# A change to a kernel

A Trainium2 kernel in raw Bass. Each change is traced through the code before it is run; then its result is given, and at the end why.

## The inputs

From the reference program:

~~~python
kernel_name = 'mk_xattn_ffn_d4_seqx_r8_f6d955'
~~~

The reference program's inputs, by name, type and shape:

~~~text
x: float32 [4, 512, 128]
ctx_1024: float32 [4, 32, 128]
mask_Bx1xS2_if1: int32 [4, 1, 32]
mask_BxSxS2_if1: int32 [4, 512, 32]
L0_xattn_Wq: float32 [128, 128]
L0_xattn_Wk: float32 [128, 128]
L0_xattn_Wv: float32 [128, 128]
L0_xattn_Wo: float32 [128, 128]
L0_ffn_gate_w: float32 [128, 8]
L0_ffn_fc_w: float32 [8, 128, 512]
L0_ffn_proj_w: float32 [8, 512, 128]
L1_xattn_Wq: float32 [128, 128]
L1_xattn_bq: float32 [128]
L1_xattn_Wk: float32 [128, 128]
L1_xattn_bk: float32 [128]
L1_xattn_Wv: float32 [128, 128]
L1_xattn_bv: float32 [128]
L1_ffn_Wr: float32 [128, 8]
L1_ffn_br: float32 [8]
L1_ffn_W1: float32 [8, 128, 256]
L1_ffn_b1: float32 [8, 256]
L1_ffn_W2: float32 [8, 256, 128]
L1_ffn_b2: float32 [8, 128]
L2_xattn_Wq: float32 [128, 1024]
L2_xattn_Wkv: float32 [128, 2048]
L2_xattn_Wout: float32 [1024, 128]
L2_xattn_bout: float32 [128]
L2_ffn_w1: float32 [512, 128]
L2_ffn_conv_w: float32 [512, 1, 3]
L2_ffn_conv_b: float32 [512]
L2_ffn_w2: float32 [128, 512]
L3_xattn_Wq: float32 [128, 128]
L3_xattn_bq: float32 [128]
L3_xattn_Wk: float32 [128, 128]
L3_xattn_bk: float32 [128]
L3_xattn_Wv: float32 [128, 128]
L3_xattn_bv: float32 [128]
L3_xattn_Wo: float32 [128, 128]
L3_xattn_bo: float32 [128]
L3_ffn_w_gate: float32 [128, 8]
L3_ffn_w_gate_up: float32 [8, 128, 1024]
L3_ffn_w_down: float32 [8, 512, 128]
~~~

## The kernel

This version passes the check below. Parts that the changes do not touch are left out, as marked.

~~~python
from contextlib import ExitStack
import concourse.bass as bass
from concourse import mybir
F32 = mybir.dt.float32
F32R = mybir.dt.float32r
BF16 = mybir.dt.bfloat16
I32 = mybir.dt.int32
ACT = mybir.ActivationFunctionType
ALU = mybir.AluOpType
AX = mybir.AxisListType
P = 128
B, S, D = 4, 512, 128
K = 32
H = 16
DK = D // H
HK = H * K
# ... lines 17 to 21 left out
E, TOPK = 8, 2
# ... lines 23 to 58 left out
MOE = [
    dict(up=512, f=512, act=ACT.Gelu, bias=False),
    dict(up=256, f=256, act=ACT.Relu, bias=True),
    dict(up=1024, f=512, act=ACT.Silu, bias=False),
]
def build(nc, p0, p1, p3, cols, rows, bias, x, mask0, mask3, fc0, pj0, fc1, pj1, fc3, pj3,
          wkv, wq2, wout2, w1t, w2t, cw, out):
    ctx = ExitStack()
    with ctx:
# ... lines 68 to 80 left out
        bank = [ctx.enter_context(nc.psum_tensor(f"bank{i}", [P, 512], F32)) for i in range(8)]
# ... lines 82 to 129 left out
        bq1, bk1, bq3, bk3 = (col[:, i:i + 1] for i in range(4))
# ... lines 131 to 139 left out
        M1 = sb("M1", [P, B, K], F32)
        r1 = sb("r1", [P, B, K], F32)
        br_all = sb("br_all", [P, E], F32)
        V1 = sb("V1", [K, B, D], F32)
# ... lines 144 to 146 left out
        kT = sb("kT", [P, B, K], F32)
        with nc.sbuf_tensor("bias_rows", [P, E * D], BF16) as bias_rows:
            pass
        M = sb("M", [P, B, HK], F32)
# ... lines 151 to 206 left out
        with ExitStack() as attention_tiles:
# ... lines 208 to 212 left out
            XT = at("XT", [P, TILES, P], F32)
# ... lines 214 to 252 left out
        const_ready, pool_chain, dve_chain = (
            sem(n) for n in ("const_ready", "pool_chain", "dve_chain"))
# ... lines 255 to 268 left out
        ex_t, ex_xc, ex_w, ex_up, ex_act, ex_dn, ex_y = (
            sem(n) for n in ("ex_t", "ex_xc", "ex_w", "ex_up", "ex_act", "ex_dn", "ex_y"))
        stored = sem("stored")
        in_w1, in_w3, in_col, in_row, in_bias, in_rows, in_mask3, in_l2, in_ff2 = (
            sem(n) for n in ("in_w1", "in_w3", "in_col", "in_row", "in_bias", "in_rows", "in_mask3", "in_l2", "in_ff2"))
        s1_mm, s1_evac, s2_mm, s2_evac, s2_act, r_mm, r_evac = (
            sem(n) for n in ("s1_mm", "s1_evac", "s2_mm", "s2_evac", "s2_act", "r_mm", "r_evac"))
# ... lines 276 to 284 left out
        ex_mul = sem("ex_mul")
# ... lines 286 to 306 left out
        def _(sp):
# ... lines 308 to 312 left out
            sp.dma_start(bias_s[:, :], bias).then_inc(in_bias, 16)
            sp.dma_start(col[:, :], cols).then_inc(in_col, 16)
# ... lines 315 to 404 left out
        def _(pool):
            n = [0]
            def link(ins):
                n[0] += 1
                ins.then_inc(pool_chain, 1)
                pool.wait_ge(pool_chain, n[0])
# ... lines 411 to 420 left out
            pool.memset(first_bf[0:PARTS, :], 1.0)
            pool.memset(ones_f[:, :], 1.0)
            pool.memset(batch_mask[:, :], 1.0)
            pool.memset(late[:, :], 1.0)
            pool.memset(head_mask[:, :], 1.0)
            link(pool.memset(chunk_mask[:, :], 1.0))
            link(pool.affine_select(out=head_mask[:, :], in_=head_mask[:, :], compare_op=ALU.is_ge, fill=0.0,
                                    base=0, pattern=[[-DK, H]], channel_multiplier=1))
            link(pool.affine_select(out=head_mask[:, :], in_=head_mask[:, :], compare_op=ALU.is_ge, fill=0.0,
                                    base=DK - 1, pattern=[[DK, H]], channel_multiplier=-1))
            link(pool.affine_select(out=chunk_mask[:, :], in_=chunk_mask[:, :], compare_op=ALU.is_ge, fill=0.0,
                                    base=0, pattern=[[-K, HPC]], channel_multiplier=1))
            link(pool.affine_select(out=chunk_mask[:, :], in_=chunk_mask[:, :], compare_op=ALU.is_ge, fill=0.0,
                                    base=K - 1, pattern=[[K, HPC]], channel_multiplier=-1))
            link(pool.affine_select(out=before_bf[:, :], in_=ones_bf[:, :], compare_op=ALU.is_ge, fill=0.0,
                                    base=-1, pattern=[[1, P]], channel_multiplier=-1))
            bm = batch_mask[:, :].rearrange("p (b k) -> p b k", b=B)
            link(pool.affine_select(out=bm, in_=bm, compare_op=ALU.is_ge, fill=0.0,
                                    base=0, pattern=[[-K, B], [0, K]], channel_multiplier=1))
            link(pool.affine_select(out=bm, in_=bm, compare_op=ALU.is_ge, fill=0.0,
                                    base=K - 1, pattern=[[K, B], [0, K]], channel_multiplier=-1))
            link(pool.affine_select(out=late[:, :], in_=late[:, :], compare_op=ALU.is_ge, fill=0.0,
                                    base=-K, pattern=[[0, 1]], channel_multiplier=1))
            pool.iota(expert_i[:, :], [[-1, E]], base=E, channel_multiplier=0)
            pool.iota(token_i[:, :], [[TOPK * P, TILES]], base=0, channel_multiplier=TOPK)
            pool.iota(place_row_i[:, :], [[1, SLOTS]], base=E * TILES - USED, channel_multiplier=0).then_inc(const_ready, 1)
            pool.wait_ge(const_ready, 1)
            pool.tensor_copy(prefer[:, :], expert_i[:, :])
            pool.tensor_copy(ident_bf[:, :], ident[:, :])
            for scan in (cum_a[:, :], cum_b[:, :], ahead_a[:, :, :, :], ahead_b[:, :, :, :]):
                ins = pool.memset(scan, 0.0)
            link(ins)
            pool.sem_inc(const_ready, 1)
            def scatter(layer, group, tile, choice):
                pool.wait_ge(const_ready, 3)
                pool.wait_ge(routed, GROUPS * layer + (2 if group else 1))
                pool.indirect_dma_start(
                    out=xw_dram, out_offset=bass.IndirectOffsetOnAxis(ap=slot_i[:, choice, tile:tile + 1], axis=0),
                    in_=XW[:, tile, :], in_offset=None).then_inc(scattered[group], 16)
            def put(layer, t):
                s = t % RING
                pool.wait_ge(dest_ready, layer * SLOTS + t + 1)
                pool.wait_ge(ex_y, layer * SLOTS + t + 1)
                if t == 0 and layer:
                    pool.wait_ge(half_done, GROUPS * layer)
# ... lines 466 to 471 stand in the diff
                pool.wait_ge(routed, GROUPS * layer + 1)
                for tile in range(GT):
                    scatter(layer, 0, tile, 0)
                if layer == 1:
                    pool.wait_ge(a1_o, B)
                for tile in range(GT):
                    scatter(layer, 0, tile, 1)
                pool.wait_ge(scattered[0], 16 * MOVES * (layer + 1))
                pool.wait_ge(routed, GROUPS * layer + 2)
# ... lines 481 to 491 stand in the diff
                               in_=score_rows[:, :, :].rearrange("p b (h k) -> p (b h) k", h=H),
                               compare_op=ALU.not_equal, fill=1.0, base=-PARTS, pattern=[[0, B * H], [-1, K]],
                               channel_multiplier=1).then_inc(sel_ready, 1)
            pool.wait_ge(xn_ready, TILES)
            pool.tensor_copy(token_f[:, :], token_i[:, :])
            link(pool.tensor_copy(place_row[:, :], place_row_i[:, :]))
            link(pool.iota(number_i[:, 0:SEGMENTS], [[0, KINDS], [1, E]], base=0, channel_multiplier=0))
            pool.tensor_copy(value[:, 1, :], number_i[:, 0:SEGMENTS])
            link(pool.tensor_copy(expert_no[:, :], number_i[:, 0:SEGMENTS]))
            pool.tensor_scalar(home[:, :], expert_no[:, 0:E], float(TILES * P), None, ALU.mult)
            link(pool.tensor_scalar(tile_home[:, :], expert_no[:, :], float(TILES), -float(E * TILES - USED), ALU.mult, ALU.add))
            link(pool.iota(number_i[:, 0:1], [[0, 1]], base=0, channel_multiplier=1))
            pool.tensor_copy(place_no[:, :], number_i[:, 0:1])
            link(pool.memset(ends[:, 0, :], 0.0))
            pool.sem_inc(const_ready, 1)
            pool.wait_ge(s_mm, TILES)
            pool.memset(bias2[:, :, :].rearrange("p e d -> p (e d)").bitcast(F32), 0.0).then_inc(bias_clear, 1)
            experts(0)
            pool.wait_ge(ex_dn, SLOTS)
            pool.memset(cb[:, :].bitcast(F32), 0.0).then_inc(cb_clear, 1)
            experts(1)
            experts(2)
        @block.scalar
        def _(act):
            def evac_xt(n, batches=range(B)):
                for q in batches:
                    act.wait_ge(xt_mm, turn_of(n, q) + 1)
                    act.activation(XT[:, q * BT:(q + 1) * BT, :], bank[4 + q][:, :].rearrange("p (t c) -> p t c", c=P),
                                   ACT.Copy).then_inc(xt_ready, 1)
            def setup(i):
                for b in range(B):
                    act.wait_ge(setup_mm, i * (B + 2) + 2 + b)
                    act.activation(M[:, b, :], bank[1 + b % 2][:, :], ACT.Copy).then_inc(m_evac, 1)
            def attention(a):
                for s in range(TILES + 4):
                    if s < TILES:
                        act.wait_ge(s_sub, a * TILES + s + 1)
                        act.activation(PR[:, s % 2, :], PR[:, s % 2, :], ACT.Exp, scale=float(DK) ** -0.5).then_inc(s_exp, 1)
                    j = s - 1
                    if 0 <= j < TILES:
                        act.wait_ge(pt_mm, a * TILES + j + 1)
                        act.activation(PT[:, j % 2, :, :], bank[2 + j % 2][:, :].rearrange("p (c t) -> p c t", c=HC),
                                       ACT.Copy).then_inc(pt_ready, 1)
                    j = s - 3
# ... lines 536 to 541 stand in the diff
                act.activation(e2[:, :], de[:, :], ACT.Exp).then_inc(ex_ready, 1)
            def experts(layer):
                L = MOE[layer]
                f = L["f"]
                nc_f = f // P
                base = layer * SLOTS
                def x_copy(t, s):
                    act.wait_ge(ex_t, t + base + 1)
                    act.activation(xT[s][:, :], bank[4 + s][:, 0:P], ACT.Copy).then_inc(ex_xc, 1)
                def activate(t, s):
                    act.wait_ge(ex_up, t + base + 1)
                    dst = gb[s % 2] if L["up"] > L["f"] else hT[s]
                    act.activation(dst[:, 0:nc_f, :], bank[s % 2][:, 0:f].rearrange("p (c t) -> p c t", c=nc_f),
                                   L["act"]).then_inc(ex_act, 1)
                def y_copy(t, s, turn):
                    if layer or not isinstance(turn, int) or turn:
                        act.wait_ge(y_put[s], 16 * (layer * uses(SLOTS, s)) + 16 * turn)
                    act.wait_ge(ex_dn, t + base + 1)
                    act.activation(Y[:, s, :], bank[6 + s % 2][:, 0:D], ACT.Copy).then_inc(ex_y, 1)
                def step(i, u):
                    t = RING * i + u
                    x_copy(t + 3, (u + 1) % 2)
                    activate(t + 2, (u + 2) % RING)
                    y_copy(t, u, i)
                x_copy(0, 0)
                x_copy(1, 1)
                activate(0, 0)
                x_copy(2, 0)
                activate(1, 1)
                for u in range(RING):
                    step(0, u)
                with act.Fori(1, ROUNDS) as i:
                    for u in range(RING):
                        step(i, u)
                for u in range(STEPS % RING):
                    step(ROUNDS, u)
                activate(SLOTS - 1, (SLOTS - 1) % RING)
                for t in range(STEPS, SLOTS):
                    y_copy(t, t % RING, t // RING)
            def attention1(g):
                sc = PR[:, 0, g * GT * K:(g + 1) * GT * K]
                act.wait_ge(a1_sub, g + 1)
                act.activation(sc, sc, ACT.Exp, scale=float(D) ** -0.5).then_inc(a1_exp, 1)
                for b in range(g * GB, (g + 1) * GB):
                    act.wait_ge(a1_pt, b + 1)
                    act.activation(PT1[:, b * BT:(b + 1) * BT, :], bank[b % 4][0:K, :].rearrange("p (t c) -> p t c", t=BT),
                                   ACT.Copy).then_inc(a1_ptc, 1)
            def setup2():
                for i, dst in enumerate((kall, vall)):
                    act.wait_ge(s2_mm, i + 1)
                    for c in range(2):
                        act.activation(dst[:, c * 512:(c + 1) * 512], bank[4 + 2 * i + c][:, :], ACT.Copy).then_inc(s2_act, 1)
                act.wait_ge(s2_mm, 3)
                for c in range(2):
                    act.activation(vsum[:, c * 512:(c + 1) * 512], bank[4 + c][:, :], ACT.Copy).then_inc(s2_act, 1)
                act.wait_ge(s2_mm, 4)
                for c in range(2):
                    act.activation(attn2[:, c * 512:(c + 1) * 512], bank[6 + c][:, :], ACT.Copy, scale=1.0 / K).then_inc(s2_act, 1)
            def xattn2():
                act.wait_ge(x2_t, 1)
                act.activation(XL[:, :], bank[6][:, 0:B * K], ACT.Copy).then_inc(x2_xl, 1)
                act.wait_ge(x2_m, 1)
                act.activation(e16[:, :, :], e16[:, :, :], ACT.Exp).then_inc(x2_e, 1)
                for c in range(2):
                    act.wait_ge(x2_ot, c + 1)
                    act.activation(oT[:, c * 4:(c + 1) * 4, :],
                                   bank[2 + c][:, :].rearrange("p (c r) -> p c r", c=4), ACT.Copy).then_inc(x2_otc, 1)
                act.wait_ge(x2_y, 1)
                act.activation(XL[:, :], bank[4][:, 0:B * K], ACT.Copy).then_inc(x2_yc, 1)
            def ffn2():
                def x_high(b):
                    act.wait_ge(f2_xt, b + 1)
                    act.activation(xqh[:, b % 2, 1:S + 1], bank[6][:, :], ACT.Copy).then_inc(f2_xh, 1)
                def hidden(i):
                    act.wait_ge(f2_h, i + 1)
                    if i >= ZBUFS:
                        act.wait_ge(f2_zq, i - ZBUFS + 1)
                    act.activation(Z[:, i % ZBUFS, :], bank[i % 4][:, :], ACT.Silu).then_inc(f2_z, 1)
                def turned(i):
                    act.wait_ge(f2_qt, i + 1)
                    act.activation(zqT[:, i % 2, :, :], bank[4 + i % 2][:, 0:F2 // 2].bitcast(BF16)
                                   .rearrange("p (c t) -> p c t", c=F2C), ACT.Copy).then_inc(f2_qtc, 1)
                x_high(0)
                for p in range(TILES // 2 + 1):
                    if p % 2 == 0 and p // 2 + 1 < B:
                        x_high(p // 2 + 1)
                    if p < TILES // 2:
                        hidden(2 * p)
                        hidden(2 * p + 1)
                    if p:
                        turned(2 * p - 2)
                        turned(2 * p - 1)
            setup(0)
# ... lines 635 to 640 stand in the diff
            for g in range(GROUPS):
                batches = range(g * GB, (g + 1) * GB)
                if g == 0:
                    evac_xt(2, batches)
                attention1(g)
                evac_xt(3, batches)
                router(1 * GROUPS + g)
                if g == 0:
                    evac_xt(2, range(GB, B))
            experts(1)
            setup2()
            setup(1)
            xattn2()
            ffn2()
            evac_xt(4)
            attention(1)
            evac_xt(5)
            for g in range(GROUPS):
                router(2 * GROUPS + g)
            experts(2)
        @block.vector
        def _(dve):
            n = [0]
            def link(ins):
                n[0] += 1
                ins.then_inc(dve_chain, 1)
                dve.wait_ge(dve_chain, n[0])
            def ln_stats(tiles):
                for j, t in enumerate(tiles):
                    ins = dve.bn_stats(stats[:, j, :], X[:, t, :])
                link(ins)
            def ln_aggregate(tiles, first=0):
                for j in range(len(tiles)):
                    ins = dve.bn_aggr(mv[:, j, :], stats[:, first + j, :])
                link(ins)
            def ln_rstd(nt):
                v, a, b = var_eps[:, 0:nt], y_squared[:, 0:nt], minus_half_vyy[:, 0:nt]
                link(dve.tensor_scalar(v, mv[:, 0:nt, 1], EPS, None, ALU.add))
                link(dve.tensor_scalar(half_bits[:, 0:nt], v.bitcast(I32), 1, None, ALU.logical_shift_right))
                link(dve.tensor_scalar(seed_bits[:, 0:nt], half_bits[:, 0:nt], -1.0, RSQRT_SEED, ALU.mult, ALU.add))
                y = seed_bits[:, 0:nt].bitcast(F32)
                for k in range(3):
                    link(dve.tensor_tensor(a, y, y, ALU.mult))
                    link(dve.scalar_tensor_tensor(out=b, in0=v, scalar=-0.5, in1=a, op0=ALU.mult, op1=ALU.mult))
                    link(dve.scalar_tensor_tensor(out=rstd[:, 0:nt], in0=b, scalar=1.5, in1=y, op0=ALU.add, op1=ALU.mult))
# ... lines 686 to 715 left out
            def keys(i):
                dve.wait_ge(setup_mm, i * (B + 2) + 1)
                kps = bank[0][:, 0:P].rearrange("p (b k) -> p b k", b=B)
                if i == 0:
                    link(dve.tensor_copy(kT[:, :, :], kps))
                else:
                    link(dve.memset(bq_cols[:, :, :], 0.0))
                    dve.tensor_copy(bq_cols[:, :, :].rearrange("p a b -> p (a b)")[:, 0::B + 1], bq3.broadcast_to([P, B]))
                    link(dve.tensor_scalar(kT[:, :, :], kps, bk3, None, ALU.add))
                for b in range(B):
                    dve.tensor_tensor(kbd[:, b, :, :], kT[:, b, :].unsqueeze(1).broadcast_to([P, H, K]),
# ... lines 727 to 775 left out
            def choices(layer, g):
# ... lines 777 to 780 left out
                if layer == 1:
                    link(dve.tensor_tensor(lg[:, :, :], logits, br_all[:, :].unsqueeze(1).broadcast_to(flat), ALU.add))
# ... lines 783 to 883 left out
            def experts(layer, ups):
# ... lines 885 to 902 left out
                    dve.tensor_tensor(hT[s][:, :, :], gb[s % 2][:, :, :], bank[2 + s % 2][:, :].rearrange("p (c t) -> p c t", c=4),
                                      ALU.mult).then_inc(ex_mul, 1)
                dve.wait_ge(in_experts[layer], 16 * (len(ups) + 1) * E)
                for t in range(RING):
                    weights(t)
                shares(layer, 1)
                destinations(0)
                for t in range(SLOTS):
                    if layer == 2:
                        multiply(t)
                    if t + RING < SLOTS:
                        dve.wait_ge(ex_up, base + t + 1)
                        weights(t + RING)
                    if t + 1 < SLOTS:
                        destinations(t + 1)
                    if t == SLOTS - 3:
                        for i in range(PIECES // GROUPS):
                            add_results(layer, i)
                dve.sem_inc(half_done, 1)
            def add_results(layer, i):
                dve.wait_ge(y_loaded[i], 16 * (layer + 1))
                for c in range(TOPK):
                    for t in range(i * PT_TILES, (i + 1) * PT_TILES):
                        ins = dve.scalar_tensor_tensor(out=X[:, t, :], in0=YT[:, t, c * D:(c + 1) * D], scalar=gates[:, c, t:t + 1],
                                                       in1=X[:, t, :], op0=ALU.mult, op1=ALU.add)
                    link(ins)
                if layer == 2:
                    dve.sem_inc(out_ready, 1)
            def combine_second(layer, c):
                for i in range(PIECES // GROUPS, PIECES):
                    dve.wait_ge(y_loaded[i], 16 * (layer + 1))
                    for t in range(i * PT_TILES, (i + 1) * PT_TILES):
                        ins = dve.scalar_tensor_tensor(out=X[:, t, :], in0=YT[:, t, c * D:(c + 1) * D], scalar=gates[:, c, t:t + 1],
                                                       in1=X[:, t, :], op0=ALU.mult, op1=ALU.add)
                link(ins)
                if c == TOPK - 1:
                    dve.sem_inc(half_done, 1)
            def combine_pieces():
                for i in range(PIECES // GROUPS, PIECES):
                    dve.wait_ge(y_loaded[i], 16 * 3)
                    for t in range(i * PT_TILES, (i + 1) * PT_TILES):
                        dve.scalar_tensor_tensor(out=X[:, t, :], in0=YT[:, t, 0:D], scalar=gates[:, 0, t:t + 1],
                                                 in1=X[:, t, :], op0=ALU.mult, op1=ALU.add).then_inc(first_added, 1)
                    for t in range(i * PT_TILES, (i + 1) * PT_TILES):
                        dve.wait_ge(first_added, t - GT + 1)
# ... lines 948 to 969 stand in the diff
                                       r1[:, g * GB:(g + 1) * GB, :].unsqueeze(2).broadcast_to([P, GB, BT, K]), ALU.add))
                link(dve.tensor_reduce(top, pr, AX.X, ALU.max))
                dve.tensor_tensor(sc, pr, top.unsqueeze(2).broadcast_to([P, GT, K]), ALU.subtract).then_inc(a1_sub, 1)
                if g == 0:
                    weight_sums()
                dve.wait_ge(a1_exp, g + 1)
                link(dve.tensor_reduce(total, sc, AX.X, ALU.add))
                link(dve.reciprocal(total, total))
                dve.tensor_tensor(pr, sc, total.unsqueeze(2).broadcast_to([P, GT, K]), ALU.mult).then_inc(a1_p, 1)
            def attention1_add(g):
                batches = range(g * GB, (g + 1) * GB)
                for b in batches:
                    dve.wait_ge(a1_o, b + 1)
                    xv = X[:, b * BT:(b + 1) * BT, :]
                    dve.tensor_tensor(xv, xv, bank[4 + b][:, :].rearrange("p (t d) -> p t d", d=D),
                                      ALU.add).then_inc(a1_added, 1)
                dve.wait_ge(a1_added, batches[-1] + 1)
            def mean_value():
                dve.wait_ge(s2_mm, 5)
                dve.tensor_copy(vo[:, :], bank[4][:, 0:D]).then_inc(s2_evac, 1)
            def masked_result():
                dve.wait_ge(s2_mm, 6)
                dve.tensor_copy(U[:, :, :], bank[5][:, :].rearrange("p (b d) -> p b d", b=B)).then_inc(s2_evac, 1)
            def quantise_x(first, count):
                def of_batches(a):
                    return a.rearrange("p (b t) d -> p b t d", b=B)[:, :, first:first + count, :]
                tiles = [b * BT + i for b in range(B) for i in range(first, first + count)]
                nt = len(tiles)
                top, scale, inv = amax[:, 0:nt], qscale[:, 0:nt], qinv[:, 0:nt]
                ln_stats(tiles)
                ln_aggregate(tiles)
                ln_rstd(nt)
                for j, t in enumerate(tiles):
                    ins = dve.tensor_scalar(XQ[:, t, :], X[:, t, :], mv[:, j, 0:1], rstd[:, j:j + 1], ALU.subtract, ALU.mult)
                link(ins)
                link(dve.tensor_reduce(top.rearrange("p (b t) -> p b t", b=B), of_batches(XQ[:, :, :]), AX.X, ALU.max,
                                       apply_absolute_value=True))
                link(dve.tensor_scalar(top, top, 1e-5, None, ALU.max))
                link(dve.reciprocal(scale, top))
                dve.tensor_scalar(inv, top, 1.0 / 127.0, None, ALU.mult)
                link(dve.tensor_scalar(scale, scale, 127.0, None, ALU.mult))
                for j, t in enumerate(tiles):
                    ins = dve.tensor_scalar(XQ[:, t, :], XQ[:, t, :], qscale[:, j:j + 1], ROUND, ALU.mult, ALU.add)
                link(ins)
                for j, t in enumerate(tiles):
# ... lines 1015 to 1109 left out
                x_low(0)
                def pair_stats(p):
                    for i in (2 * p, 2 * p + 1):
                        ins = dve.bn_stats(stats[:, i, :], X[:, i, :])
                    return ins
                for p in range(TILES // 2 + 2):
                    if p % 2 == 0 and p // 2 + 1 < B:
                        x_low(p // 2 + 1)
                    if p >= 2:
                        add(p - 2)
                    if p < TILES // 2:
                        quantise(p)
                    if p == 2:
                        dve.wait_ge(in_mask3, 16)
                        link(dve.tensor_scalar(mfill[0:PARTS + K, :], mask3_i, 0, FILL, ALU.is_equal, ALU.mult))
                        dve.memset(mfill[0:PARTS, :], 1.0).then_inc(mrow_ready, 1)
                    if p >= 3:
                        dve.wait_ge(f2_added, 2 * p - 4)
                        pair_stats(p - 3)
                dve.wait_ge(f2_added, TILES)
                link(pair_stats(TILES // 2 - 1))
                ln_aggregate(everything)
                ln_rstd(TILES)
                ln_scale(everything, XNR[:, :, :], xn_ready)
            dve.memset(pad_rows[:, :, 0:D], 0.0)
            dve.memset(pad_rows[:, :, D], -1.0).then_inc(pads_ready, 1)
            dve.wait_ge(in_x[0], 16)
            for t in half(0):
                dve.bn_stats(stats[:, t, :], X[:, t, :])
            dve.wait_ge(in_w0, 16)
            dve.wait_ge(const_ready, 1)
            keys(0)
            dve.tensor_copy(ctx4[:, :, :, :], ctxT.rearrange("p (b k) -> p b k", b=B).unsqueeze(2)
                            .broadcast_to([P, B, HPC, K])).then_inc(ctx4_ready, 1)
            dve.wait_ge(in_x[1], 16)
            for t in half(1):
                ins = dve.bn_stats(stats[:, t, :], X[:, t, :])
            link(ins)
            ln_aggregate(everything)
            mask_row()
            ln_rstd(TILES)
            ln_scale(everything, XNR[:, :, :], xn_ready)
            values(0)
            split_biases()
            attention(0)
# ... lines 1155 to 1161 stand in the diff
            attention1_softmax(0)
            ternary_weights()
            attention1_add(0)
            layer_norm(half(0), XN0, xn_ready)
            combine_second(0, 0)
            weight_taps()
            choices(1, 0)
            combine_second(0, 1)
            places(1, 0)
            layer_norm(half(1), XN1, xn_ready)
            shares(1, 0)
            attention1_softmax(1)
            attention1_add(1)
            layer_norm(half(1), XN1, xn_ready)
            router(1, 1)
            dve.wait_ge(in_rows, 48)
            experts(1, [UP1])
            keys(1)
            mean_value()
            masked_result()
            dve.wait_ge(s2_evac, 2)
            split_taps()
            for c in range(TOPK):
                combine_second(1, c)
            xattn2()
            ffn2()
            attention(1)
            for g in range(GROUPS):
                router(2, g)
            experts(2, [GATE3, UP3])
            combine_pieces()
        @block.tensor
        def _(pe):
            def keys(wk):
                pe.matmul(bank[0][:, 0:P], wk, ctxT, start=True, stop=True).then_inc(setup_mm, 1)
            def setup(i, wq, wv):
                ev = i * (B + 1)
                for b in range(B):
                    batch_keys = kbd[:, b, :, :].rearrange("p h k -> p (h k)")
                    pe.wait_ge(setup_evac, ev + b + 1)
                    if b >= 2:
                        pe.wait_ge(m_evac, i * B + b - 1)
                    pe.matmul(bank[1 + b % 2][:, :], wq, batch_keys, start=True, stop=True).then_inc(setup_mm, 1)
                    if i:
                        ins = pe.matmul(bank[4][0:B, :], bq_cols[:, b, :], batch_keys, start=(b == 0), stop=(b == B - 1))
# ... lines 1207 to 1215 left out
            def setup1():
                pe.wait_ge(in_w1, 16)
                pe.wait_ge(in_col, 16)
                pe.wait_ge(in_row, 16)
                pe.matmul(bank[6][:, 0:P], wk1, ctxT, start=True, stop=True).then_inc(s1_mm, 1)
                pe.wait_ge(s1_evac, 1)
                keys = kT[:, :, :].rearrange("p b k -> p (b k)")
                pe.matmul(bank[4][:, 0:P], wq1, keys, start=True, stop=True).then_inc(s1_mm, 1)
                pe.matmul(bank[5][:, 0:P], bq1.broadcast_to([P, P]), keys, start=True, stop=True)
                pe.matmul(bank[5][:, P:P + E], ones_row[:, :], br1, start=True, stop=True).then_inc(s1_mm, 1)
                for b in range(B):
                    dst = bank[7][0:K, b * D:(b + 1) * D]
                    pe.matmul(dst, ctxT[:, b * K:(b + 1) * K], wv1, start=True, stop=False)
                    ins = pe.matmul(dst, ones_row[:, 0:K], bv1, start=False, stop=True)
                ins.then_inc(s1_mm, 1)
            def attention1_scores(n, g):
                if g == 1:
                    pe.wait_ge(fs_read, 1)
                for j in range(g * GT, (g + 1) * GT):
                    b = j // BT
                    pe.wait_ge(xt_ready, turn_of(n, b) + 1)
                    ins = pe.matmul(bank[0][:, j * K:(j + 1) * K], XT[:, j, :], M1[:, b, :], start=True, stop=True)
                ins.then_inc(a1_s, 1)
            def attention1_values(g):
# ... lines 1240 to 1246 left out
                for b in batches:
                    pe.wait_ge(a1_ptc, b + 1)
                    for j in range(BT):
                        ins = pe.matmul(bank[4 + b][:, j * D:(j + 1) * D], PT1[:, b * BT + j, :], V1[:, b, :],
# ... lines 1251 to 1373 left out
            def attention(a, n):
                def tokens_out(q):
                    pe.wait_ge(xt_ready, turn_of(n, q) + 1)
                def scores(s):
# ... lines 1378 to 1381 left out
                    pe.matmul(bank[s % 2][:, :], XT[:, s, :], M[:, b, :], start=True, stop=False)
# ... lines 1383 to 1410 left out
                                            start=True, stop=True)
                        ins.then_inc(o_mm, 1)
                    if s + 1 < TILES:
                        scores(s + 1)
                    j = s - 3
                    if 0 <= j < TILES:
                        pe.wait_ge(o_norm, a * TILES + j + 1)
                        if j:
                            pe.wait_ge(ot_ready, a * TILES + j)
                        else:
                            tokens_out(2)
                        pe.transpose(bank[6][:, 0:P], ON[:, j % 2, :], ident[:, :]).then_inc(ot_mm, 1)
                    j = s - 4
                    if 0 <= j < TILES:
                        pe.wait_ge(ot_ready, a * TILES + j + 1)
                        if j:
                            pe.wait_ge(x_added, a * TILES + j)
                        else:
                            tokens_out(3)
                        if a == 0:
                            ins = pe.matmul(bank[7][:, 0:D], OT[:, j % 2, :], wo0, start=True, stop=True)
                        else:
                            pe.matmul(bank[7][:, 0:D], OT[:, j % 2, :], wo3, start=True, stop=False)
                            ins = pe.matmul(bank[7][:, 0:D], first_bf[:, :], bo_rows[:, :], start=False, stop=True)
                        ins.then_inc(wo_mm, 1)
            def logits(n, g, gate_w):
                transposes(n, range(g * GB, (g + 1) * GB))
                for j in range(GT):
                    t = g * GT + j
                    pe.wait_ge(xt_ready, turn_of(n, t // BT) + 1)
                    ins = pe.matmul(bank[2 * g][:, j * E:(j + 1) * E], XT[:, t, :], gate_w, start=True, stop=True)
                ins.then_inc(lg_mm, 1)
            def ranks(layer, g):
                pe.wait_ge(both_ready, layer * GROUPS + g + 1)
                rank = bank[2 * g + 1][:, 0:GT * E]
                count = bank[2 * g + 1][:, GT * E:(GT + 2) * E].rearrange("p (i e) -> p i e", e=E)
                pe.matmul(rank, before_bf[:, :], both[:, g, :, :].rearrange("p t e -> p (t e)"), start=True, stop=False)
                pe.matmul(rank, ones_bf[:, :], ahead_a[:, g, PAD - 1:-1, :].rearrange("p t e -> p (t e)"),
                          start=False, stop=True)
                pe.matmul(count, ones_bf[:, :], ahead_a[:, g, PAD + GT // 2 - 1::GT // 2, :],
                          start=True, stop=True).then_inc(rank_mm, 1)
            def table(layer):
                pe.wait_ge(table_ready, layer + 1)
                pe.matmul(bank[1][:, 0:2 * SLOTS], ones_f[0:SLOTS, :], entries[0:SLOTS, :, :].rearrange("s i t -> s (i t)"),
                          start=True, stop=True).then_inc(table_mm, 1)
# ... lines 1456 to 1461 stand in the diff
            def experts(layer, up, dn):
                L = MOE[layer]
                nc_f = L["f"] // P
                base = layer * SLOTS
                done = ex_mul if L["up"] > L["f"] else ex_act
                done_base = 0 if L["up"] > L["f"] else base
                def id_of(t):
                    _, values = nc.values_load_multi_w_load_instructions(
                        eid_i[0:1, bass.ds(t, 1)], engines=[mybir.EngineType.PE], min_val=0, max_val=E - 1,
                        skip_runtime_bounds_check_because="the numbers are clamped where they are made", bass_reorder=False)
                    return values[0]
                def tr_x(t, s4, turn):
                    pe.wait_ge(x_loaded[s4], 16 * (layer * uses(SLOTS, s4)) + 16 * (turn + 1))
                    pe.transpose(bank[4 + s4 % 2][:, 0:P], xrow[s4][:, 0:D], ident[:, :]).then_inc(ex_t, 1)
                def up_mm(t, s4, first=False):
                    pe.wait_ge(ex_xc, t + base + 1)
                    pe.wait_ge(ex_w, t + base + 1)
                    if not first:
                        pe.wait_ge(done, t + (done_base - 1))
                    for k in range(len(up)):
                        for c in range(nc_f):
                            dst = bank[2 * k + s4 % 2][:, c * P:(c + 1) * P]
                            at = k * L["f"] + c * P
                            ins = pe.matmul(dst, wcur[:, s4, at:at + P], xT[s4 % 2][:, :], start=True, stop=not L["bias"])
                            if L["bias"]:
                                ins = pe.matmul(dst, wcur[:, s4, 256:384].bitcast(BF16)[:, c * P:(c + 1) * P],
                                                first_bf[:, :], start=False, stop=True)
                    ins.then_inc(ex_up, 1)
                def dn_mm(t, s4, e, first=False, last=False):
                    if last:
                        pe.wait_ge(done, t + done_base + 1)
                    if not first:
                        pe.wait_ge(ex_y, t + (base - 1))
                    y = bank[6 + s4 % 2][:, 0:D]
                    for c in range(nc_f):
                        ins = pe.matmul(y, hT[s4][:, c, :], dn[:, bass.ds(e, 1), c * P:(c + 1) * P].rearrange("p a d -> p (a d)"),
                                        start=(c == 0), stop=(c == nc_f - 1 and not L["bias"]))
                    if L["bias"]:
                        ins = pe.matmul(y, first_bf[:, :], bias2[:, bass.ds(e, 1), :].rearrange("p a f -> p (a f)"),
                                        start=False, stop=True)
                    ins.then_inc(ex_dn, 1)
                pe.wait_ge(experts_known, layer + 1)
                tr_x(0, 0, 0)
                tr_x(1, 1, 0)
                up_mm(0, 0, first=True)
                tr_x(2, 2, 0)
                up_mm(1, 1, first=True)
                def round_of(i, steps, first=False):
                    t = RING * i
                    for u in range(steps):
                        e = id_of(t + u)
                        tr_x(t + u + 3, (u + 3) % RING, i + (u + 3) // RING)
                        up_mm(t + u + 2, (u + 2) % RING)
                        dn_mm(t + u, u, e, first=first and u < 2)
                round_of(0, RING, first=layer == 0)
                with pe.Fori(1, ROUNDS) as i:
                    round_of(i, RING)
                round_of(ROUNDS, STEPS % RING)
                up_mm(SLOTS - 1, (SLOTS - 1) % RING)
                for t in range(STEPS, SLOTS):
                    dn_mm(t, t % RING, id_of(t), last=True)
            pe.wait_ge(const_ready, 1)
            pe.wait_ge(in_w0, 16)
            keys(wk0)
            setup(0, wq0, wv0)
            transposes(0)
# ... lines 1528 to 1535 stand in the diff
            attention1_scores(2, 0)
            means()
            attention1_values(0)
            taps()
            logits(3, 0, gate1)
            ranks(1, 0)
            transposes(2, range(GB, B))
            attention1_scores(2, 1)
            attention1_values(1)
            logits(3, 1, gate1)
            ranks(1, 1)
            table(1)
            pe.wait_ge(in_rows, 48)
            pe.wait_ge(in_experts[1], 16 * 2 * E)
            experts(1, [UP1], DOWN1)
            pe.wait_ge(in_w3, 16)
            keys(wk3)
            setup2()
            masked_result()
            setup(1, wq3, wv3)
            xattn2()
            ffn2()
            transposes(4)
            pe.wait_ge(in_key_rows, 16)
            pe.wait_ge(mrow_ready, 2)
            attention(1, 4)
            router(2, 5, gate3)
            pe.wait_ge(in_experts[2], 16 * 3 * E)
            experts(2, [GATE3, UP3], DOWN3)
def kernel(**inputs):
    import numpy as _np
    import concourse.bacc as _bacc
    from concourse import mybir as _mybir
    from concourse.bass_utils import run_bass_kernel_spmd as _run
    a = {k: _np.asarray(v) for k, v in inputs.items()}
    ctxT = a["ctx_1024"].reshape(-1, 128).T
    columns = [a[k][:, None] for k in ("L1_xattn_bq", "L1_xattn_bk", "L3_xattn_bq", "L3_xattn_bk")]
    arrays = {
        "p0": _np.concatenate([ctxT, a["L0_xattn_Wk"].T, a["L0_xattn_Wq"], a["L0_xattn_Wv"].T, a["L0_xattn_Wo"].T,
                               a["L0_ffn_gate_w"]], axis=1),
        "p1": _np.concatenate([a["L1_xattn_Wk"].T, a["L1_xattn_Wq"], a["L1_xattn_Wv"].T, a["L1_ffn_Wr"]], axis=1),
        "p3": _np.concatenate([a["L3_xattn_Wk"], a["L3_xattn_Wq"].T, a["L3_xattn_Wv"], a["L3_xattn_Wo"],
                               a["L3_ffn_w_gate"]], axis=1),
        "cols": _np.concatenate(columns, axis=1),
        "rows": _np.concatenate([a["L1_xattn_bv"], a["L3_xattn_bv"], a["L2_xattn_bout"],
                                 a["L1_ffn_br"]])[None],
        "bias": _np.concatenate([a["L1_ffn_b1"].reshape(-1), a["L1_ffn_b2"].reshape(-1),
# ... lines 1583 to 1609 left out
~~~

## The check

Each version is built for the chip and then run in the instruction-level simulator with its race detector on. The run must end, and the outputs must be finite and agree with the reference within bounds. A version can fail by a data race, a semaphore race, a deadlock, NaN or inf, wrong values, a read of memory that it has not written, or a refusal by the build. The simulator fills memory that was never written with NaN and refuses most reads of bytes that still belong to an earlier tile.

## Change 1, to the kernel above

~~~diff
--- before.py
+++ after.py
@@ -466,6 +466,9 @@
                 pool.indirect_dma_start(
                     out=yt_dram, out_offset=bass.IndirectOffsetOnAxis(ap=dest_i[:, t:t + 1], axis=0),
                     in_=Y[:, s, :], in_offset=None).then_inc(y_put[s], 16)
+            def pause(layer):
+                if layer == 2:
+                    link(pool.memset(M[:, 0, :], 0.0))
             def experts(layer):
                 if layer == 0:
                     pool.wait_ge(pads_out, 16 * ((E * TILES + SPARE) // RING))
@@ -481,11 +484,14 @@
                 for tile in range(GT, GT + GT // 2):
                     for choice in range(TOPK):
                         scatter(layer, 1, tile, choice)
+                        pause(layer)
                 for t in range(SLOTS):
                     put(layer, t)
                     if t < GT // 2:
                         for choice in range(TOPK):
+                            pause(layer)
                             scatter(layer, 2, GT + GT // 2 + t, choice)
+                        pause(layer)
             pool.memset(UP1[:, :, 256:384], 0.0).then_inc(bias_clear, 1)
             link(pool.memset(score_rows[:, :, :], 0.0))
             pool.affine_select(out=score_rows[:, :, :].rearrange("p b (h k) -> p (b h) k", h=H),
@@ -536,6 +542,16 @@
                     if 0 <= j < TILES:
                         act.wait_ge(ot_mm, a * TILES + j + 1)
                         act.activation(OT[:, j % 2, :], bank[6][:, 0:P], ACT.Copy).then_inc(ot_ready, 1)
+            def setup1():
+                act.wait_ge(in_col, 16)
+                act.wait_ge(s1_mm, 1)
+                act.activation(kT[:, :, :], bank[6][:, 0:P].rearrange("p (b k) -> p b k", b=B), ACT.Identity,
+                               bias=bk1).then_inc(s1_evac, 1)
+                act.wait_ge(s1_mm, 4)
+                act.activation(M1[:, :, :], bank[4][:, 0:P].rearrange("p (b k) -> p b k", b=B), ACT.Copy).then_inc(s1_evac, 1)
+                act.activation(br_all[:, :], bank[5][:, P:P + E], ACT.Copy).then_inc(s1_evac, 1)
+                act.activation(r1[:, :, :], bank[5][:, 0:P].rearrange("p (b k) -> p b k", b=B), ACT.Copy).then_inc(s1_evac, 1)
+                act.activation(V1[:, :, :], bank[7][0:K, :].rearrange("p (b d) -> p b d", b=B), ACT.Copy).then_inc(s1_evac, 1)
             def router(r):
                 act.wait_ge(dl_ready, r + 1)
                 act.activation(ex[:, :, :], dl[:, :, :], ACT.Exp)
@@ -635,6 +651,7 @@
             evac_xt(0)
             attention(0)
             evac_xt(1)
+            setup1()
             for g in range(GROUPS):
                 router(g)
             experts(0)
@@ -948,22 +965,12 @@
                         ins = dve.scalar_tensor_tensor(out=X[:, t, :], in0=YT[:, t, D:2 * D], scalar=gates[:, 1, t:t + 1],
                                                        in1=X[:, t, :], op0=ALU.mult, op1=ALU.add)
                     ins.then_inc(out_ready, 1)
-            def setup1():
-                dve.wait_ge(in_col, 16)
-                dve.wait_ge(s1_mm, 1)
-                dve.tensor_scalar(kT[:, :, :], bank[6][:, 0:P].rearrange("p (b k) -> p b k", b=B), bk1, None,
-                                  ALU.add).then_inc(s1_evac, 1)
-                dve.wait_ge(s1_mm, 4)
-                dve.tensor_copy(M1[:, :, :], bank[4][:, 0:P].rearrange("p (b k) -> p b k", b=B))
-                dve.tensor_copy(br_all[:, :], bank[5][:, P:P + E])
-                dve.tensor_copy(r1[:, :, :], bank[5][:, 0:P].rearrange("p (b k) -> p b k", b=B))
-                link(dve.tensor_copy(V1[:, :, :], bank[7][0:K, :].rearrange("p (b d) -> p b d", b=B)))
-                dve.sem_inc(s1_evac, 1)
             def attention1_softmax(g):
                 columns = slice(g * GT * K, (g + 1) * GT * K)
                 sc = PR[:, 0, columns].rearrange("p (t k) -> p t k", k=K)
                 pr = PR[:, 1, columns].rearrange("p (t k) -> p t k", k=K)
                 top, total = l1_max[:, 0:GT], l1_sum[:, 0:GT]
+                dve.wait_ge(s1_evac, 5)
                 dve.wait_ge(a1_s, g + 1)
                 link(dve.tensor_tensor(PR[:, 1, columns].rearrange("p (b t k) -> p b t k", b=GB, t=BT),
                                        bank[0][:, columns].rearrange("p (b t k) -> p b t k", b=GB, t=BT),
@@ -1155,7 +1162,6 @@
             dve.wait_ge(const_ready, 3)
             for g in range(GROUPS):
                 router(0, g)
-            setup1()
             XN0, XN1 = XNR[:, 0:GT, :], XNR[:, GT:TILES, :]
             experts(0, [UP0])
             layer_norm(half(0), XN0, xn_ready)
@@ -1456,6 +1462,8 @@
             def router(layer, n, gate_w):
                 for g in range(GROUPS):
                     logits(n, g, gate_w)
+                if layer == 0:
+                    setup1()
                 for g in range(GROUPS):
                     ranks(layer, g)
                 table(layer)
@@ -1528,8 +1536,7 @@
             pe.wait_ge(mrow_ready, 1)
             attention(0, 0)
             router(0, 1, gate0)
-            setup1()
-            pe.wait_ge(s1_evac, 2)
+            pe.wait_ge(s1_evac, 5)
             pe.wait_ge(in_experts[0], 16 * 2 * E)
             experts(0, [UP0], DOWN0)
             transposes(2, range(GB))
~~~

### Trace

1. The diff, hunk by hunk.
- Pool, `pause`: a linked memset of `M[:, 0, :]` (512 fp32 = 2048 bytes per partition), only for `layer == 2`; semaphore `pool_chain`.
- Pool, `experts`: calls `pause` between scatters of groups 1 and 2.
- ACT: new `setup1`, reading banks 6, 4, 5, 7 and writing `kT`, `M1`, `br_all`, `r1`, `V1`; waits `in_col`, `s1_mm`; increments `s1_evac` five times.
- ACT program: `setup1()` after `evac_xt(1)`, before `router(g)`.
- DVE: `setup1` removed with its `in_col` and `s1_mm` waits; `attention1_softmax` gains `dve.wait_ge(s1_evac, 5)`.
- DVE program: the call removed.
- PE `router`: for layer 0, `setup1()` goes between the logits and the ranks.
- PE program: the old call goes; the wait becomes `s1_evac, 5`.

2. `pause`: who else uses `M`? ACT `setup` writes it, and PE reads it in `attention` (`XT[:, s, :], M[:, b, :]`). The first layer-2 pause comes after `pool.wait_ge(routed, GROUPS * layer + 2)`, a value of 6 with two groups. DVE runs `attention(1)` and then both `router(2, g)`, so that count comes from DVE after the attention results were added. The last output product, `wo_mm`, follows every score matmul on PE, and the Trainium skill (TensorE) says matmuls start and complete in program order. DVE's consumption of `wo_mm`, before the normalisation that feeds `router`, therefore covers the reads of `M`. The DVE body is left out, but `x_added` is waited for by PE after `wo_mm`, and the layer-2 logits need the finished X. No printed line reads `M` later.

3. `bias_rows` is opened and closed just before `M`, and has E*D*2 = 2048 bytes, the size of `M[:, 0, :]`. Could the memset wipe live biases? Biases exist only where `bias=True`, which is `MOE[1]`; PE waits `in_rows, 48` before layer 1, and `setup(1)` then writes all of `M` anyway. By layer 2 the rows are dead. Whether a left-out line views `M` under another name cannot be seen.

4. `pool_chain` counting. With TILES = 16 and GT = 8, the first loop has 4 tiles times 2 choices = 8 pauses; the second has t = 0..3 with 2+1 = 12. That is 20 unrolled links, each adding one and waiting for the new `n[0]`. Only Pool increments this semaphore in the printed code. Consecutive memsets of the same bytes are thereby ordered. The operand is fp32 SBUF, legal for GpSimd. No pause waits on another engine, and the scatter counts on `scattered` are untouched, so it only delays.

5. PE `setup1` in the new place, banks. `logits(1, g)` transposes into the banks that ACT reads as `bank[4 + q]`, and writes logits to `bank[2 * g]`: banks 0 and 2. `setup1` writes banks 6, 4, 5, 7. Are the transposes read out first? `logits` for g = 0 waits `xt_ready` for t = 0..7 (batches 0, 1), and for g = 1 for t = 8..15 (batches 2, 3). All four ACT copies are complete before the first `setup1` matmul. DVE may be reading banks 0 and 2 meanwhile; these are different banks. `ranks` uses banks 1 and 3 and `table` bank 1, so neither meets ACT's reads of 4 to 7.

6. The handshake. PE: keys matmul to bank 6, `s1_mm` = 1; wait `s1_evac` 1. ACT: waits `s1_mm` 1, writes `kT`, `s1_evac` = 1. PE: bank 4 (`s1_mm` 2), bank 5 twice (3), bank 7 for four batches (4). ACT waits 4, then increments for `M1`, `br_all`, `r1`, `V1`: 2, 3, 4, 5. Can the PE wait for 1 be met by a later increment? Those four sit behind `s1_mm` 4, which PE raises only after that wait. The value 5 needs all five. ACT is strict FIFO and increments are attached to the instructions.

7. Can the new order lock? ACT reaches `setup1` after `evac_xt(1)`, which needs only the transposes. PE reaches it after both logits, without any router result. ACT's `router` then waits `dl_ready`, which DVE makes from the logits already written. PE's `ranks` waits `both_ready`, which may need ACT's exp; ACT gets there once PE has done its four steps. No cycle. PE now also waits `in_w1`, `in_col`, `in_row` before the ranks. `in_col` comes from a printed early `sp.dma_start(col[:, :], cols)`. The `p1` load and the row load lie in left-out lines; whether they depend on routing cannot be read here.

8. `kT` is reused: DVE `keys(0)` wrote it and DVE built `kbd` from it. Before, the writer was DVE itself; now ACT overwrites it. PE `setup(0)` waits `setup_evac, ev + b + 1` for every b before using `kbd`, long before its `s1_mm` 1, and ACT waits that. So the DVE reads are ordered before ACT's write. Later, `keys(1)` on DVE rewrites `kT`: DVE has by then waited `s1_evac` 5, which follows `s1_mm` 4 and so the PE reads.

9. The ACT instructions. `ACT.Identity` takes `bias=bk1`, a `[P, 1]` column. The Trainium skill (ScalarE) gives `func(scale * in + bias)` with the bias a per-partition pointer, and identity has a budget of 1 ULP. So `kT` gets the same sum as `tensor_scalar` with add. The rest are Copy from PSUM to fp32 SBUF; ACT may read PSUM. Inputs and outputs share shapes: 128 columns as 4 by 32, 8 columns, and `[32, 4, 128]` for `V1`. `col` is covered by ACT's own `in_col` wait.

10. The waits lost on DVE. `keys(1)` reads `bq3` and `bk3`, columns of `col`, and had its `in_col` ordering from the old `setup1`. Now DVE waits `s1_evac` 5, raised by ACT after `act.wait_ge(in_col, 16)`. That ordering passes through, well before `keys(1)`.

11. Readers of the new outputs. `r1`: `attention1_softmax`, after the new wait. `br_all`: `choices(1, 0)`, which follows `attention1_softmax(0)`; `router(1, 1)` comes later still. `M1` and `V1`: PE `attention1_scores` and `attention1_values`, after `pe.wait_ge(s1_evac, 5)`. Between the removed call and the first softmax DVE runs only `experts(0, [UP0])` and `layer_norm`; the add of `br_all` is under `layer == 1`.

12. Bank reuse after `setup1`: `experts(0)` transposes into bank 4 and 5 and writes banks 6 and 7, on PE after `s1_evac` 5. ACT has read banks 4, 5 and 7 by then and bank 6 earlier. The old threshold of 2 would by itself cover only the first two increments; the diff raised it to match the five increments.

13. No fault follows from the printed lines. The riskiest new access is ACT's write of `kT` over bytes DVE read, closed by `pe.wait_ge(setup_evac, ev + b + 1)` and then `s1_mm`; next is the memset of `M`, closed by `pool.wait_ge(routed, GROUPS * layer + 2)`. The residue is a left-out alias of `M` or a load order for `p1`. The forecast is a pass.

Verdict before the run: it passes the check (chance of passing: 87 in 100).

### Result

The version passed the check.

## Why change 1 passed

A near version failed with a data race:

~~~text
RaceCondition: Single-core race (core 0)
WRITE(hT0) without proper synchronization with prior op WRITE(XT) which is Pool instruction #220, but this WRITE is only synchronized with Pool instructions through #123.
Prior Instruction I-2216 :  PL Memset out=[dt.float32@XT_set:[[2048, 128], [1, 512]]] mode=Const constant=0  update:S[pool_chain]++1
Current Instruction I-6378 : DVE TensorTensor wait:S[ex_act]>=79 out=[dt.float32@hT0_set:[[512, 128], [1, 512]]] in=[dt.float32@gb0_set:[[512, 128], [1, 512]], dt.float32@bank2_set:[[512, 128], [1, 512]]] op=AluOpType.mult  update:S[ex_mul]++1
~~~

From that version to this one:

~~~diff
--- before.py
+++ after.py
@@ -469,5 +469,5 @@
             def pause(layer):
                 if layer == 2:
-                    link(pool.memset(XT[:, 0:4, :], 0.0))
+                    link(pool.memset(M[:, 0, :], 0.0))
             def experts(layer):
                 if layer == 0:
~~~

The likeliest place to break is the bytes that `pause` clears, because its memset runs beside the layer-2 experts and no printed wait by another engine follows `pool_chain`. It writes `M`, made by `M = sb("M", ...)` outside `attention_tiles`. Its last users are ACT `setup(1)` and the score matmuls of `attention(1)`. Both precede the routing that Pool awaits in `pool.wait_ge(routed, GROUPS * layer + 2)`, and no printed expert code touches `M`.

The near version differs only in `link(pool.memset(XT[:, 0:4, :], 0.0))`. `XT` is made with `at` inside `with ExitStack() as attention_tiles`. The message shows that `hT0` shares its bytes: the DVE multiply, waiting on `ex_act` at 79, is ordered with Pool only through #123, while the memset is #220. The `link` orders Pool with itself alone. So a finished attention is not enough; the bytes must also have no next owner whose writes are not ordered with the memset. That rule comes from the message.

The moved `setup1` also holds: `s1_mm` 1 to 4 and five `s1_evac` increments order PE, ACT and DVE, with a wait for 1 before PE reads `kT` and waits for 5 before the other readers.

On a chip. No chip run of this version is shown, and a pass in the simulator leaves that open.

The trace in hindsight. The forecast was right. Step 2 decided the `M` question by the `routed` wait, and steps 6 to 11 closed the handshake of `setup1`. Recounted: 8 + 12 = 20 pauses of 2048 bytes per partition each, and five `s1_evac` increments. The trace checked `M` against the earlier `bias_rows`, but left a later owner of its bytes as an alias doubt in step 13, though that was the sharpest risk: the near version fails exactly so on `XT`. The pass settles that doubt and the `p1` load order of step 7, for this checker. Steps 2, 3 and 7 rested partly on left-out lines; the value 2 for GROUPS is inferred.

To carry over. When a write is added late to an old SBUF buffer, check not only that its readers are done but also whether its scope has closed and another buffer owns the bytes, and which engine's wait orders the two.
